# A change to a kernel

A Trainium2 kernel in raw Bass for eight cores. Each change is traced through the code before it is run; then its result is given, and at the end why.

## The inputs

From the reference program:

~~~python
kernel_name = 'mk_prb_d1_jaxref_1024_361a39'
def setup_inputs(seed: int = 0):
    np.random.seed(seed)
    _w = jnp.asarray
    def _L0_attn_setup():
        import jax, jax.numpy as jnp
        import numpy as np
        D_MODEL = 1024
        D_STATE = 128
        BATCH = 8
        SEQ = 4096
        key = jax.random.key(seed)
        ks = jax.random.split(key, 10)
        s = 0.1
        return {'x': jax.random.normal(ks[0], (BATCH, SEQ, D_MODEL), dtype=jnp.float32), 'Wi': jax.random.normal(ks[1], (D_STATE, D_MODEL), dtype=jnp.float32) * 0.02, 'bi': jnp.zeros((D_STATE,), dtype=jnp.float32), 'Ws': jax.random.normal(ks[2], (D_STATE, D_MODEL), dtype=jnp.float32) * 0.02, 'bs': jnp.zeros((D_STATE,), dtype=jnp.float32), 'Wo': jax.random.normal(ks[3], (D_MODEL, D_STATE), dtype=jnp.float32) * 0.02, 'bo': jnp.zeros((D_MODEL,), dtype=jnp.float32), 'A': jax.random.normal(ks[4], (D_STATE, D_STATE), dtype=jnp.float32) * s, 'B': jax.random.normal(ks[5], (D_STATE, D_STATE), dtype=jnp.float32) * s, 'C': jax.random.normal(ks[6], (D_STATE, D_STATE), dtype=jnp.float32) * s}
    _L0_attn_in = _L0_attn_setup()
    def _L0_ffn_setup():
        import jax, jax.numpy as jnp
        import numpy as np
        B, S, H, E, I, K = (2, 2048, 1024, 8, 1024, 2)
        ALPHA, LIMIT = (1.702, 7.0)
        key = jax.random.key(seed)
        ks = jax.random.split(key, 5)
        sc = 0.02
        return {'hidden_states': jax.random.normal(ks[0], (B, S, H), jnp.float32), 'router_weight': jax.random.normal(ks[1], (H, E), jnp.float32) * sc, 'gate_up_proj': jax.random.normal(ks[2], (E, H, 2 * I), jnp.float32) * sc, 'gate_up_proj_bias': jnp.zeros((E, 2 * I), jnp.float32), 'down_proj': jax.random.normal(ks[3], (E, I, H), jnp.float32) * sc, 'down_proj_bias': jnp.zeros((E, H), jnp.float32)}
    _L0_ffn_in = _L0_ffn_setup()
    _d = {
        "L0_attn_x": _L0_attn_in["x"],
        "L0_attn_Wi": _L0_attn_in["Wi"],
        "L0_attn_bi": _L0_attn_in["bi"],
        "L0_attn_Ws": _L0_attn_in["Ws"],
        "L0_attn_bs": _L0_attn_in["bs"],
        "L0_attn_Wo": _L0_attn_in["Wo"],
        "L0_attn_bo": _L0_attn_in["bo"],
        "L0_attn_A": _L0_attn_in["A"],
        "L0_attn_B": _L0_attn_in["B"],
        "L0_attn_C": _L0_attn_in["C"],
        "L0_ffn_router_weight": _L0_ffn_in["router_weight"],
        "L0_ffn_gate_up_proj": _L0_ffn_in["gate_up_proj"],
        "L0_ffn_gate_up_proj_bias": _L0_ffn_in["gate_up_proj_bias"],
        "L0_ffn_down_proj": _L0_ffn_in["down_proj"],
        "L0_ffn_down_proj_bias": _L0_ffn_in["down_proj_bias"],
    }
    _x0 = _d["L0_attn_x"]
    _d["L0_attn_x"] = jax.random.normal(jax.random.fold_in(jax.random.key(seed), 1), (2, 8192, 1024), dtype=_x0.dtype)
    del _x0
    return _d
~~~

## The kernel

This version passes the check below. Parts that the changes do not touch are left out, as marked.

~~~python
import numpy as np
import concourse.bass as bass
import concourse.mybir as mybir
from contextlib import ExitStack
from concourse.bass_utils import run_bass_kernel_spmd
F32 = mybir.dt.float32
BF16 = mybir.dt.bfloat16
I32 = mybir.dt.int32
U32 = mybir.dt.uint32
AX = mybir.AxisListType.X
ALU = mybir.AluOpType
ACT = mybir.ActivationFunctionType
DM = 1024
NTOK = 2048
W = 128
LCH = 32
NCH = NTOK // LCH
WCH = 96
WOFF = W - WCH
NSTEP = WCH + LCH
TW = W + NTOK
NDC = DM // 128
NT = NTOK // 128
NEXP = 8
NI = 1024
EPS = 1e-5
ALPHA = 1.702
LIMIT = 7.0
NB = 39
GR = 3
NG = NB // GR
NR = 3
GUS = 2 * NI * NDC
GH = GUS // 2
DNS = NI * NDC
BIG = 4096.0
UNITS = 9
PRE = (8, 4, 4, 4)
NPRE = sum(PRE)
YS_S = UNITS * (NG - 1) + 1
W11_S = YS_S + 4
TURNS = (0, 1, 2, 3, 4, 6, 5, 7, 8)
class Count:
    def __init__(self, engine):
        self.engine = engine
        self.values = {}
    def inc(self, ins, sem):
        self.values[sem.name] = self.values.get(sem.name, 0) + 1
        ins.then_inc(sem, 1)
        return sem, self.values[sem.name]
    def after(self, mark):
        self.engine.wait_ge(mark[0], mark[1])
def build_nc():
    nc = bass.Bass("TRN2", target_bir_lowering=False)
    def din(name, shape):
        return nc.dram_tensor(name, shape, F32, kind="ExternalInput").ap()
# ... lines 57 to 65 left out
    d_WoT = din("WoT", [128, DM])
# ... lines 67 to 72 left out
    d_rc = din("consts", [128, 192])
    d_W0 = din("W0", [NEXP * 128, GUS // 2])
    d_W1 = din("W1", [NEXP * 128, GUS // 2])
    d_Wd = din("Wd", [NEXP * 128, DNS])
    d_y = nc.dram_tensor("y", [NTOK, DM], F32, kind="ExternalOutput").ap()
    d_z = nc.dram_tensor("z", [NB * 128, DM], BF16, kind="Internal").ap()
    d_xn = nc.dram_tensor("xn", [NTOK, DM], BF16, kind="Internal").ap()
    d_gub = nc.dram_tensor("gub", [3, 128, 128], BF16, kind="Internal").ap()
    d_bo = nc.dram_tensor("bo3", [3, 128, 8], BF16, kind="Internal").ap()
    wgu_at = -(-nc.sbuf_base // 32) * 32
    wd_at = wgu_at + 2 * NR * GUS
    with ExitStack() as es:
        def sb(name, shape, dt):
            return es.enter_context(nc.sbuf_tensor(name, shape, dt))
        def ps(name, shape, dt):
            return es.enter_context(nc.psum_tensor(name, shape, dt))
        def sem(name):
            return es.enter_context(nc.semaphore(name))
        wgu = sb("wgu", [128, NR * GUS], BF16)
        wd = sb("wd", [128, NR * DNS], BF16)
        xg = sb("xg", [128, GR, DM], BF16)
        mix = sb("mix", [128, 13 * 512], BF16)
        actT = sb("actT", [128, GR, DM], BF16)
        zbuf = sb("zbuf", [128, 3, DM], BF16)
        SPb = sb("SPb", [128, 1 + TW], BF16)
        Dt = sb("Dt", [128, TW + LCH], BF16)
        G = sb("G", [128, NTOK], BF16)
# ... lines 100 to 105 left out
        sI32 = sb("sI32", [128, 128], F32)
        sWoT = sb("sWoT", [128, DM], BF16)
        sWr = sb("sWr", [128, NDC, 8], BF16)
        sbi = sb("sbi", [128, 1], F32)
        sbs = sb("sbs", [128, 1], F32)
        brow = sb("brow", [128, 2 * NI], BF16)
        sdm = sb("sdm", [128, 1], F32)
        bpart = sb("bpart", [128, 3, 136], BF16)
        stri = sb("stri", [128, 2, 128], BF16)
        ones = sb("ones", [128, 128], BF16)
        rc = sb("rc", [128, 192], F32)
        bn = sb("bn", [128, 4, 2, 6], F32)
        mv = sb("mv", [128, 4, 2], F32)
        sd = sb("sd", [128, 4, 2], F32)
        epst = sb("epst", [128, 1], F32)
        ohm = sb("ohm", [128, NT, 8], BF16)
        wtm = sb("wtm", [128, NT, 11], F32)
        vals = sb("vals", [128, 2, NT, 4], BF16)
        gidx = sb("gidx", [128, NB], U32)
        zidx = sb("zidx", [128, 2, NT], U32)
        wsl = sb("wsl", [128, NB], F32)
        rgt = sb("rgt", [128, 2, NB], U32)
        ohe = sb("ohe", [128, NB], BF16)
        lx0 = sb("lx0", [128, NG, NR], U32)
        lxd = sb("lxd", [128, NG, NR], U32)
        pgu = [ps("pg0", [128, 512], F32), ps("pu0", [128, 512], F32),
               ps("pg1", [128, 512], F32), ps("pu1", [128, 512], F32)]
        py = [ps("py0", [128, 512], F32), ps("py1", [128, 512], F32)]
        ptr = ps("ptr", [128, 1024], BF16)
        pch = ps("pch", [128, 512], F32)
        xln = wgu[:, GUS:3 * GUS].bitcast(F32)
        xwt = G[:].bitcast(F32)
        xfm = wd[:, DNS:2 * DNS].rearrange("p (t d f) -> p t d f", d=NDC, f=128)
        u_bf = wd[:, 2 * DNS:2 * DNS + TW]
        tmp = wd[:, 2 * DNS + TW:3 * DNS].bitcast(F32)
        tmpi = wd[:, 2 * DNS + TW:3 * DNS].bitcast(I32)
        def tm(lo, shape, of=tmp):
            n = 1
            for k in shape:
                n *= k
            names = "abc"[:len(shape)]
            flat = of[:, lo:lo + n]
            if len(shape) == 1:
                return flat
            return flat.rearrange("p (%s) -> p %s" % (" ".join(names), " ".join(names)),
                                  **{x: k for x, k in zip(names, shape)})
        r8 = [tm(128 * i, [NT, 8]) for i in range(3)]
# ... lines 153 to 158 left out
        sloti = tm(928, [2, NT], tmpi)
        ex8 = tm(960, [4, 16])
        cmpk = tm(1024, [8, 15])
        fj = tm(1152, [4, NB])
        ge = tm(1312, [NB, 9])
        li24 = tm(1664, [NB, 8])
        pm_sb = tm(1984, [2, NB, 2])
        gexp = tm(2144, [NG, 9])
        gev = tm(2272, [NG, 9])
        lis = tm(2400, [NG, NR])
        bsrc = tm(2144, [136])
        brest = tm(2304, [136])
        el_g = [mix[:, 512 * i:512 * (i + 1)] for i in range(2)]
        el_s = [mix[:, 512 * i:512 * (i + 1)] for i in range(2, 4)]
        el_u = [mix[:, 512 * i:512 * (i + 1)] for i in range(4, 7)]
        xT = mix[:, 3584:3584 + GR * DM].rearrange("p (i f) -> p i f", f=DM)
        ohp = mix[:, 0:4096].rearrange("p (k t f) -> p k t f", k=2, f=128)
        eqb = mix[:, 4096:4096 + 32 * NB].rearrange("p (i b) -> p i b", b=NB)
        rmap = wgu[:, 2 * GUS + GH:2 * GUS + GH + 32 * NB * 4].rearrange("p (w i b v) -> p w i b v", w=2, b=NB, v=2)
        sWiT = actT[:, 0].rearrange("p (d f) -> p d f", f=128)
        sWsT = actT[:, 1].rearrange("p (d f) -> p d f", f=128)
        sdbo = brow[0:11, 0:DM]
        sgub = brow[32:56, :]
        ys_bf = SPb[:, 0:NTOK]
        w11 = Dt[0:11, 0:NTOK]
        Dl = Dt[:, 0:TW].rearrange("p (l c) -> p l c", c=TW // LCH)
        pxt = [ptr[:], py[1][:].bitcast(BF16)]
        plog = pgu[3][:, 0:128].rearrange("p (t e) -> p t e", e=8)
        prank = py[0][:, 0:128].rearrange("p (t e) -> p t e", e=8)
        ptot = py[0][:, 128:256].rearrange("p (t e) -> p t e", e=8)
        pmap = pgu[2][:, 0:NB * 4].rearrange("p (w b v) -> p w b v", w=2, v=2)
        def XN(t):
            if t == NT:
                return xg[:, 0]
            return wgu[:, t * DM:(t + 1) * DM] if t < 8 else wd[:, (t - 8) * DM:(t - 7) * DM]
        def XR(t):
            at = (t // 4) * GUS + (t % 4) * 2 * DM if t < 12 else GH + (t - 12) * 2 * DM
            return wgu[:, at:at + 2 * DM].bitcast(F32)
        def ZR(t, k):
            at = (1 + t % 8 // 4) * GUS + GH + (t % 4 * 2 + k) * DM
            return wgu[:, at:at + DM]
        def X(t):
            return xwt if t == NT else xln[:, t * DM:(t + 1) * DM]
        s_eye = sem("s_eye")
        s_wr = sem("s_wr")
        s_proj = sem("s_proj")
        s_const = sem("s_const")
        s_late = sem("s_late")
        s_db = sem("s_db")
        s_x = [sem("s_x%d" % i) for i in range(NT + 1)]
        s_bsrc = sem("s_bsrc")
        s_bout = sem("s_bout")
        s_bias = sem("s_bias")
        s_xnd = [sem("s_xnd%d" % i) for i in range(2)]
        s_w0 = sem("s_w0")
        s_w1 = sem("s_w1")
        s_wd = sem("s_wd")
        s_l0 = sem("s_l0")
        s_l1 = sem("s_l1")
        s_ld = sem("s_ld")
        s_xg = [sem("s_xg%d" % i) for i in range(3)]
        s_z = [sem("s_z%d" % i) for i in range(3)]
        s_zr = [sem("s_zr%d" % i) for i in range(8)]
        s_y = sem("s_y")
        s_xp = sem("s_xp")
        s_xt = sem("s_xt")
        s_mu = sem("s_mu")
        s_ms = sem("s_ms")
        s_md = sem("s_md")
        s_log = sem("s_log")
        s_rank = sem("s_rank")
        s_map = sem("s_map")
        s_gu = sem("s_gu")
        s_ta = sem("s_ta")
        s_dn = sem("s_dn")
        s_tx = sem("s_tx")
        s_mstep = sem("s_mstep")
        s_mw = sem("s_mw")
        s_mys = sem("s_mys")
        s_cmb = sem("s_cmb")
        s_std = sem("s_std")
        s_xfm = sem("s_xfm")
        s_u = sem("s_u")
        s_sp = sem("s_sp")
        s_sigw = sem("s_sigw")
        s_ae = sem("s_ae")
        s_sig = sem("s_sig")
        s_yev = sem("s_yev")
        s_step = sem("s_step")
        s_w11 = sem("s_w11")
        s_ys = sem("s_ys")
        s_v = sem("s_v")
        s_init = sem("s_init")
        s_split = sem("s_split")
        s_var = sem("s_var")
        s_xn = sem("s_xn")
        s_rstd = sem("s_rstd")
        s_D = sem("s_D")
        s_dw = sem("s_dw")
        s_cnt = sem("s_cnt")
        s_ohp = sem("s_ohp")
        s_idx = sem("s_idx")
        s_tab = sem("s_tab")
        s_lx = sem("s_lx")
        s_wtm = sem("s_wtm")
        s_gate = sem("s_gate")
        s_up = sem("s_up")
        s_tw = sem("s_tw")
        s_act = sem("s_act")
        s_xT = sem("s_xT")
        s_state = sem("s_state")
        s_out = sem("s_out")
        block = es.enter_context(nc.Block())
        N_CONST = 7
        XND = 16 * NT // 2
        def normalised(e, t):
            e.wait_ge(s_xp if t % 2 else s_xn, t // 2 + 1)
        @block.gpsimd
        def _(g):
            last_token = g.to_reg(NTOK - 1)
            last_slot = g.to_reg(NB * 128 - 1)
            last_weight = g.to_reg(NEXP * 128 - 1)
            g.dma_start(sI16[:], d_eye).then_inc(s_eye, 16)
            g.dma_start(sWr[:], d_Wr).then_inc(s_wr, 16)
            for dst, src in [(sWiT, d_WiT), (sWsT, d_WsT), (sbi[:], d_bi), (sbs[:], d_bs)]:
                g.dma_start(dst, src).then_inc(s_proj, 16)
            for dst, src in [(sAT[:], d_AT), (sBT[:], d_BT), (sCT[:], d_CT), (sdm[:], d_dmask),
                             (stri[:], d_tri), (rc[:], d_rc), (sI32[:], d_eye)]:
                g.dma_start(dst, src).then_inc(s_const, 16)
            g.wait_ge(s_init, 6)
            g.dma_start(brow[0:8, 0:DM], d_dbr).then_inc(s_db, 16)
            for t in range(1, NT, 2):
                g.wait_ge(s_rstd, t // 2 + 1)
                g.tensor_scalar(XN(t), X(t), mv[:, t % 4, 0:1], sd[:, t % 4, 1:2],
                                ALU.subtract, ALU.mult).then_inc(s_xp, 1)
            g.wait_ge(s_x[NT], 16)
            g.wait_ge(s_xnd[0], XND)
            g.wait_ge(s_xt, NT // 2)
            g.dma_start(wgu[:, 0:GH], d_W0[0:128, :]).then_inc(s_w0, 16)
            g.dma_start(wgu[:, GH:GUS], d_W1[0:128, :]).then_inc(s_w1, 16)
            def gather(j):
                if j == 0:
                    g.wait_ge(s_idx, 2)
                    g.wait_ge(s_xt, NT + 1)
                    g.wait_ge(s_xnd[1], XND)
                if j >= GR:
                    g.wait_ge(s_tx, j - GR + 1)
                g.indirect_dma_start(out=xg[:, j % GR], out_offset=None, in_=d_xn,
                                     in_offset=bass.IndirectOffsetOnAxis(ap=gidx[:, j:j + 1], axis=0),
                                     bounds_check=last_token, oob_is_err=True).then_inc(s_xg[j % GR], 16)
            def load(dst, src, index, k, arrived):
                for place in range(1 if k == 0 else 0, NR):
                    g.indirect_dma_start(out=dst(place), out_offset=None, in_=src,
                                         in_offset=bass.IndirectOffsetOnAxis(ap=index[:, k, place:place + 1], axis=0),
                                         bounds_check=last_weight, oob_is_err=False).then_inc(arrived, 16)
            def load0(k):
                if k == 0:
                    g.wait_ge(s_lx, 1)
                    normalised(g, NT)
                    normalised(g, NT - 1)
                else:
                    g.wait_ge(s_gu, 6 * k - 3)
                load(lambda p: wgu[:, p * GUS:p * GUS + GH], d_W0, lx0, k, s_l0)
            def load1(k):
                if k > 0:
                    g.wait_ge(s_gu, 6 * k)
                load(lambda p: wgu[:, p * GUS + GH:(p + 1) * GUS], d_W1, lx0, k, s_l1)
            def loadd(k):
                if k == 0:
                    g.wait_ge(s_log, NT)
                    g.wait_ge(s_ms, 5)
                    g.wait_ge(s_md, 5)
                    g.wait_ge(s_lx, 2)
                    g.wait_ge(s_wtm, 1)
                else:
                    g.wait_ge(s_dn, 6 * k)
                load(lambda p: wd[:, p * DNS:(p + 1) * DNS], d_Wd, lxd, k, s_ld)
            for i in range(GR):
                gather(i)
            load0(0)
            load1(0)
            g.dma_start(wd[:, 0:DNS], d_Wd[0:128, :]).then_inc(s_wd, 16)
            g.dma_start(sWoT[:], d_WoT).then_inc(s_late, 16)
            loadd(0)
            for k in range(1, NG):
                for i in range(GR):
                    gather(GR * k + i)
                load0(k)
                load1(k)
                loadd(k)
            g.wait_ge(s_gu, 6 * NG)
            for i in range(3):
                g.wait_ge(s_z[i], 16 * NG)
            for i in range(NT):
                if i >= 8:
# ... lines 354 to 359 left out
        def _(s):
            s.dma_start(bsrc, d_bias).then_inc(s_bsrc, 16)
            for t in range(NT):
                s.dma_start(X(t), d_xm[t * 128:(t + 1) * 128, :]).then_inc(s_x[t], 16)
            s.dma_start(X(NT), d_xw[:, :]).then_inc(s_x[NT], 16)
            s.wait_ge(s_split, 3)
            for k in range(3):
                s.dma_start(d_gub[k], bpart[:, k, 0:128]).then_inc(s_bout, 16)
                s.dma_start(d_bo[k], bpart[:, k, 128:136]).then_inc(s_bout, 16)
            s.wait_ge(s_bout, 96)
            s.wait_ge(s_init, 6)
            s.dma_start(sgub, d_gub.rearrange("k (e c) f -> (k e) (c f)", e=8)).then_inc(s_bias, 16)
            s.dma_start(brow[8:11, 0:DM], d_bo.rearrange("k p f -> k (p f)")).then_inc(s_bias, 16)
            def z_out(b):
                s.wait_ge(s_yev, 2 * (b + 1))
                s.dma_start(d_z[b * 128:(b + 1) * 128, :], zbuf[:, b % 3]).then_inc(s_z[b % 3], 16)
            for b in range(NB - GR):
                z_out(b)
            for i in range(NT):
                if i == 0:
                    s.wait_ge(s_gu, 6 * NG - 3)
                if i == 12:
                    s.wait_ge(s_gu, 6 * NG)
                s.dma_start(XR(i), d_xm[i * 128:(i + 1) * 128, :]).then_inc(s_x[i], 16)
            for b in range(NB - GR, NB):
                z_out(b)
            for i in range(NT):
                s.wait_ge(s_out, 2 * (i + 1))
                s.dma_start(d_y[i * 128:(i + 1) * 128, :], XR(i)).then_inc(s_y, 16)
            s.wait_ge(s_y, 16 * NT)
        @block.tensor
        def _(t):
            lowered = t.get_value_cache()
            def load_offset(name, table, top):
                reg = t.alloc_register(name)
                t.reg_load(reg, table)
                return reg, t.snap(reg, donate=True, min_val=0, max_val=2 * top,
                                   guaranteed_mod_val=0, out_of_modulus=1024)
            def ring_matmul(out, lhs, tile, at, value, o, start, stop):
                rhs = tile[:, bass.ds((value + 2 * o) // 2, 512)]
                ins = t.matmul(out, lhs, rhs, start=start, stop=stop, skip_group_check=True)
                t.free_register(lowered.lower(rhs.offset * 2 + at))
                return ins
            def x_transposes(tc):
                normalised(t, tc)
                if tc < 2:
                    t.wait_ge(s_eye, 16)
                else:
                    t.wait_ge(s_xfm, tc - 1)
                for dc in range(NDC):
                    ins = t.transpose(pxt[tc % 2][:, dc * 128:(dc + 1) * 128],
                                      XN(tc)[:, dc * 128:(dc + 1) * 128], sI16[:])
                ins.then_inc(s_xt, 1)
            def logits(tc):
                t.wait_ge(s_xfm, tc + 1)
                if tc == 0:
                    t.wait_ge(s_wr, 16)
                for dc in range(NDC):
                    ins = t.matmul(plog[:, tc, :], xfm[:, tc % 8, dc, :], sWr[:, dc, :],
                                   start=(dc == 0), stop=(dc == NDC - 1), skip_group_check=True)
                ins.then_inc(s_log, 1)
# ... lines 421 to 487 left out
            def token_map(k):
                t.wait_ge(s_ohp, 2 + 2 * k)
                for i in range(k * NT, (k + 1) * NT):
                    ins = t.matmul(pmap[:, 0].rearrange("p b v -> p (b v)"), ohp[:, k, i % NT, :],
                                   rmap[:, 0, i].rearrange("p b v -> p (b v)"),
                                   start=(i == 0), stop=(i == 2 * NT - 1), skip_group_check=True)
                ins.then_inc(s_map, 1)
            def weight_map():
                t.wait_ge(s_ohp, 6)
                for i in range(2 * NT):
                    ins = t.matmul(pmap[:, 1].rearrange("p b v -> p (b v)"), ohp[:, i // NT, i % NT, :],
                                   rmap[:, 1, i].rearrange("p b v -> p (b v)"),
                                   start=(i == 0), stop=(i == 2 * NT - 1), skip_group_check=True)
                ins.then_inc(s_map, 1)
# ... lines 502 to 510 left out
            def bank_free(k, turn):
                if turn > 0 and TURNS[turn - 1] >= 6 and k == NG - 1:
                    turn -= 1
                if turn == 0:
                    t.wait_ge(s_xT, 3 * k + 3)
                elif TURNS[turn - 1] < 6:
                    t.wait_ge(s_ae, 6 * k + TURNS[turn - 1] + 1)
                else:
                    t.wait_ge(s_xT, 3 * (k + 1) + TURNS[turn - 1] - 5)
            def x_group(k, i):
                t.wait_ge(s_xg[i], 16 * (k + 1))
                if k > 0:
                    bank_free(k - 1, TURNS.index(6 + i))
                elif i == 0:
                    t.wait_ge(s_xfm, NT + 1)
                else:
                    t.wait_ge(s_xT, i)
                for q in range(NDC):
                    ins = t.transpose(ptr[:, q * 128:(q + 1) * 128], xg[:, i, q * 128:(q + 1) * 128], sI16[:])
                ins.then_inc(s_tx, 1)
            def act_group(k, u):
                bank_free(k, TURNS.index(u))
                t.wait_ge(s_act, 6 * k + u + 1)
                for q in range(4):
                    ins = t.transpose(ptr[:, q * 128:(q + 1) * 128],
                                      el_u[u % 3][:, q * 128:(q + 1) * 128], sI16[:])
                ins.then_inc(s_ta, 1)
# ... lines 538 to 560 left out
            def combine(n):
                i, h = divmod(n, 2)
                cols = slice(h * 512, (h + 1) * 512)
                if n == 0:
                    t.wait_ge(s_w11, 4)
                    t.wait_ge(s_ys, 4)
                    t.wait_ge(s_late, 16)
                    t.wait_ge(s_up, 6 * NG)
                if n >= 4:
                    t.wait_ge(s_out, n - 3)
# ... lines 571 to 580 left out
            def gate_up(k, u):
# ... lines 582 to 584 left out
                if k == 0:
                    if i == 0:
                        t.wait_ge(s_w1 if h else s_w0, 16)
                    elif i == 1:
                        t.wait_ge(s_l1 if h else s_l0, 32)
                elif i == 0:
                    t.wait_ge(s_l1 if h else s_l0, 16 * (2 + NR * k))
                if h == 0:
                    t.wait_ge(s_xT, j + 1)
# ... lines 594 to 617 left out
            def down(k, i):
                j = GR * k + i
                unit = 6 + i
                if k == 0:
                    if i == 0:
                        t.wait_ge(s_wd, 16)
                    elif i == 1:
                        t.wait_ge(s_ld, 32)
                elif i == 0:
                    t.wait_ge(s_ld, 16 * (2 + NR * k))
                reg, at = load_offset("dn%d" % j, rgt[0:1, 1, j:j + 1], (NR - 1) * DNS)
                for n in range(2):
                    if j > 0:
                        t.wait_ge(s_yev, 2 * j - 1 + n)
                    for ic in range(NDC):
# ... lines 633 to 636 left out
                        if ic == NDC - 1:
                            ins.then_inc(s_dn, 1)
                        if ic == 3 and n == 0:
                            background(k, unit)
                    if n == 0 and i < 2:
                        act_group(k, 4 + i)
                    elif n == (i < 2) and k + 1 < NG:
                        x_group(k + 1, i)
                t.free_register(reg)
# ... lines 646 to 648 left out
            t.wait_ge(s_db, 16)
            for k in range(NG):
                for u in range(6):
                    gate_up(k, u)
# ... lines 653 to 657 left out
        def _(v):
# ... lines 659 to 666 left out
            m_wtm = c.inc(v.memset(wtm[:], 1.0), s_v)
            c.inc(v.memset(ex8, 0.0), s_v)
            m = c.inc(v.memset(smask, 1.0), s_v)
            c.after(m)
            m_mask = c.inc(v.memset(smask[:, :, 0:1], 0.0), s_v)
            def moments(tc):
                b = tc % 4
                v.wait_ge(s_x[tc], 16)
                if tc >= 4:
                    normalised(v, tc - 4)
                c.inc(v.bn_stats(bn[:, b, 0], X(tc)[:, 0:512]), s_v)
                m = c.inc(v.bn_stats(bn[:, b, 1], X(tc)[:, 512:1024]), s_v)
                c.after(m)
                c.inc(v.bn_aggr(mv[:, b], bn[:, b].rearrange("p a s -> p (a s)")), s_var)
            def normalize(tc):
                b = tc % 4
                v.wait_ge(s_std, tc + 1)
                if tc % 2:
                    c.inc(v.reciprocal(sd[:, b, 1:2], sd[:, b, 0:1]), s_rstd)
                    return
                m = c.inc(v.reciprocal(sd[:, b, 1:2], sd[:, b, 0:1]), s_v)
                c.after(m)
                c.inc(v.tensor_scalar(XN(tc), X(tc), mv[:, b, 0:1], sd[:, b, 1:2],
                                      ALU.subtract, ALU.mult), s_xn)
            def split_biases():
                v.wait_ge(s_bsrc, 16)
                m = c.inc(v.tensor_copy(bpart[:, 0], bsrc), s_split)
                c.after(m)
                m = c.inc(v.tensor_sub(brest, bsrc, bpart[:, 0]), s_v)
                c.after(m)
                m = c.inc(v.tensor_copy(bpart[:, 1], brest), s_split)
                c.after(m)
                m = c.inc(v.tensor_sub(bsrc, brest, bpart[:, 1]), s_v)
                c.after(m)
                c.inc(v.tensor_copy(bpart[:, 2], bsrc), s_split)
            split_biases()
            for col in range(NT + 2):
                if col < NT + 1:
                    moments(col)
                if col >= 1:
                    normalize(col - 1)
            down8 = rc[:, 78:86].unsqueeze(1).to_broadcast([128, NT, 8])
            def bc8(a):
                return a.unsqueeze(2).to_broadcast([128, NT, 8])
            def one_hot(k, src, best):
                m = c.inc(v.reduce_max(m12[:, best], src, AX), s_v)
                c.after(m)
                m = c.inc(v.tensor_tensor(r8[1], src, bc8(m12[:, best]), ALU.is_equal), s_v)
                c.after(m)
                m = c.inc(v.tensor_mul(r8[2], r8[1], down8), s_v)
                c.after(m)
                m = c.inc(v.reduce_max(m12[:, 2], r8[2], AX), s_v)
                c.after(m)
                return c.inc(v.tensor_tensor(oh[:, k], r8[2], bc8(m12[:, 2]), ALU.is_equal), s_v)
            v.wait_ge(s_const, 16 * N_CONST)
            v.wait_ge(s_log, NT)
            m = one_hot(0, plog, 0)
            c.after(m)
            m = c.inc(v.scalar_tensor_tensor(r8[0], oh[:, 0], -1e30, plog, ALU.mult, ALU.add), s_v)
            c.after(m)
            m = one_hot(1, r8[0], 1)
# ... lines 728 to 752 left out
            first = ex8[:, 2, 2:10]
            m_first = c.inc(v.tensor_sub(first, ex8[:, 3, 0:8], ex8[:, 1, 0:8]), s_v)
            c.after(m_first)
            m = c.inc(v.scalar_tensor_tensor(r8[1], first.unsqueeze(1).to_broadcast([128, NT, 8]), 128.0,
                                             r8[2], ALU.mult, ALU.add), s_v)
            c.after(m)
            m = c.inc(v.tensor_add(r8[0], r8[1], prank), s_v)
# ... lines 760 to 775 left out
            m = c.inc(v.tensor_sub(slot, slot, slotp), s_v)
            c.inc(v.tensor_copy(vals[:, :, :, 0], rc[:, 158:159].unsqueeze(2).to_broadcast([128, 2, NT])), s_v)
            mw = c.inc(v.tensor_copy(vals[:, :, :, 1], rc[:, 161:177].unsqueeze(1).to_broadcast([128, 2, NT])), s_v)
            c.after(m)
            slot32 = slot.rearrange("p k t -> p (k t)")
            m = c.inc(v.tensor_tensor(eqb, rc[:, 39:78].unsqueeze(1).to_broadcast([128, 32, NB]),
                                      slot32.unsqueeze(2).to_broadcast([128, 32, NB]), ALU.is_equal), s_v)
            c.after(m)
# ... lines 784 to 787 left out
                                      ALU.is_equal), s_ohp)
                sl = slice(k * NT, (k + 1) * NT)
                c.inc(v.tensor_mul(rmap[:, 0, sl], eqb[:, sl].unsqueeze(3).to_broadcast([128, NT, NB, 2]),
                                   vals[:, k, :, 0:2].unsqueeze(2).to_broadcast([128, NT, NB, 2])), s_ohp)
            v.wait_ge(s_sigw, 1)
            mw = c.inc(v.tensor_scalar(wk[:, 1], wk[:, 0], -1.0, 1.0, ALU.mult, ALU.add), s_v)
            c.after(mw)
            mw = c.inc(v.tensor_copy(vals[:, :, :, 2], wk), s_v)
            c.after(mw)
            mw = c.inc(v.tensor_sub(vals[:, :, :, 3], wk, vals[:, :, :, 2]), s_v)
            grp = ex8[:, 0, 0:8]
            old = ex8[:, 3, 0:8]
            sooner = ex8[:, 0, 8:16]
            many = tm(1664, [8, 13])
            m = c.inc(v.tensor_tensor(many, first.unsqueeze(2).to_broadcast([128, 8, 13]),
                                      rc[:, 135:148].unsqueeze(1).to_broadcast([128, 8, 13]), ALU.is_ge), s_v)
            c.after(m)
            m = c.inc(v.reduce_sum(grp, many, AX), s_v)
            c.after(m)
            m = c.inc(v.tensor_tensor(many, ex8[:, 2, 0:8].unsqueeze(2).to_broadcast([128, 8, 13]),
                                      rc[:, 134:147].unsqueeze(1).to_broadcast([128, 8, 13]), ALU.is_gt), s_v)
            c.after(m)
            m_old = c.inc(v.reduce_sum(old, many, AX), s_v)
            v.wait_ge(s_map, 2)
            m = c.inc(v.tensor_copy(pm_sb[:, 0], pmap[:, 0]), s_v)
            c.after(m)
            m = c.inc(v.scalar_tensor_tensor(fj[:, 3], pm_sb[:, 0, :, 1], 128.0, pm_sb[:, 0, :, 0],
                                             ALU.mult, ALU.add), s_v)
            c.after(m)
            c.inc(v.tensor_scalar(gidx[:], fj[:, 3], -1.0, 0.0, ALU.add, ALU.max), s_idx)
            c.after(mw)
            for k in range(2):
                sl = slice(k * NT, (k + 1) * NT)
                c.inc(v.tensor_mul(rmap[:, 1, sl], eqb[:, sl].unsqueeze(3).to_broadcast([128, NT, NB, 2]),
                                   vals[:, k, :, 2:4].unsqueeze(2).to_broadcast([128, NT, NB, 2])), s_ohp)
            iob = rc[:, 0:39]
            m = c.inc(v.tensor_tensor(ge[:, :, 0:8], iob.unsqueeze(2).to_broadcast([128, NB, 8]),
                                      first.unsqueeze(1).to_broadcast([128, NB, 8]), ALU.is_ge), s_v)
# ... lines 826 to 828 left out
            c.after(m_ohe)
            c.inc(v.tensor_scalar(ohe[32:56], fj[32:56, 0], rc[32:56, 160:161], None, ALU.is_equal), s_tab)
            m = c.inc(v.tensor_scalar(fj[:, 1], fj[:, 0], 7.0, None, ALU.is_ge), s_v)
            c.after(m)
            m = c.inc(v.scalar_tensor_tensor(fj[:, 2], fj[:, 0], 4.0, fj[:, 1], ALU.is_ge, ALU.add), s_v)
            c.after(m)
            m = c.inc(v.scalar_tensor_tensor(fj[:, 1], fj[:, 2], -3.0, fj[:, 0], ALU.mult, ALU.add), s_v)
            c.after(m)
            c.inc(v.tensor_scalar(rgt[:, 0], fj[:, 1], -1.0, 2.0 * GUS, ALU.add, ALU.mult), s_tab)
            c.inc(v.tensor_scalar(rgt[:, 1], fj[:, 1], -1.0, 2.0 * DNS, ALU.add, ALU.mult), s_tab)
            def xt_out(k, i):
                v.wait_ge(s_tx, GR * k + i + 1)
                c.inc(v.tensor_copy(xT[:, i], ptr[:]), s_xT)
# ... lines 842 to 845 left out
            xt_out(0, 0)
            def load_index(dst, due):
                m = c.inc(v.tensor_tensor(ex8[:, 1, 0:8], due, old, ALU.max), s_v)
                c.after(m)
                m = c.inc(v.tensor_tensor(gexp, rc[:, 0:NG].unsqueeze(2).to_broadcast([128, NG, 9]),
                                          ex8[:, 1, 0:9].unsqueeze(1).to_broadcast([128, NG, 9]),
                                          ALU.is_equal), s_v)
                c.after(m)
                m = c.inc(v.tensor_mul(gev, gexp, rc[:, 125:134].unsqueeze(1).to_broadcast([128, NG, 9])), s_v)
                c.after(m)
                m = c.inc(v.reduce_sum(lis, gev.rearrange("p b (q s) -> p b s q", s=NR), AX), s_v)
                c.after(m)
                return c.inc(v.tensor_scalar(dst, lis, BIG, None, ALU.add), s_lx)
            c.after(m_old)
            m = c.inc(v.tensor_tensor(sooner, grp, rc[:, 148:156], ALU.subtract), s_v)
            c.after(m)
            m_lx = load_index(lx0[:], sooner)
            xt_out(0, 1)
            def late_tables():
                c.after(m_lx)
                load_index(lxd[:], grp)
                c.after(m_wtm)
                c.inc(v.tensor_mul(r8[0], oh[:, 0], bc8(wk[:, 0])), s_v)
                m = c.inc(v.tensor_mul(r8[1], oh[:, 1], bc8(wk[:, 1])), s_v)
                c.after(m)
                c.inc(v.tensor_add(wtm[:, :, 0:8], r8[0], r8[1]), s_wtm)
            def elementwise(n):
                gt, sg, ut = el_g[n % 2], el_s[n % 2], el_u[n % 3]
                v.wait_ge(s_gu, n + 1)
                if n >= 2:
                    v.wait_ge(s_act, n - 1)
                c.inc(v.tensor_scalar(gt, pgu[2 * (n % 2)][:], LIMIT, None, ALU.min), s_gate)
                if n >= 3:
# ... lines 879 to 883 left out
                c.after(m)
                c.inc(v.scalar_tensor_tensor(ut, ut, 1.0, sg, ALU.add, ALU.mult), s_act)
            for k in range(NG):
                if k == NG - 1:
                    v.wait_ge(s_step, NSTEP)
                    for q in range(4):
# ... lines 890 to 892 left out
                for u in range(6):
                    elementwise(6 * k + u)
                    if k == 0 and u == 0:
                        xt_out(0, 2)
                    elif k == 0 and u == 1:
                        late_tables()
                if k + 1 < NG:
                    for i in range(GR):
                        xt_out(k + 1, i)
            for n in range(2 * NT):
# ... lines 903 to 905 left out
                if h == 0:
                    v.wait_ge(s_x[i], 32)
                c.inc(v.tensor_add(XR(i)[:, cols], pgu[n % 4][:], XR(i)[:, cols]), s_out)
        @block.scalar
        def _(a):
            c = Count(a)
            def std(tc):
                b = tc % 4
                a.wait_ge(s_var, tc + 1)
                if tc == 0:
                    a.wait_ge(s_init, 6)
                if tc >= 4:
                    normalised(a, tc - 4)
                c.inc(a.activation(sd[:, b, 0:1], mv[:, b, 1:2], ACT.Sqrt, bias=epst[:]), s_std)
            def store_xn(tc):
                normalised(a, tc)
                a.dma_start(d_xn[tc * 128:(tc + 1) * 128, :], XN(tc)).then_inc(s_xnd[tc // 8], 16)
            def feature_major(tc):
                a.wait_ge(s_xt, tc + 1)
                if tc >= 8:
                    a.wait_ge(s_log, tc - 7)
                    a.wait_ge(s_ms, tc // 4 - 1)
                c.inc(a.copy(xfm[:, tc % 8], pxt[tc % 2]), s_xfm)
            def u_and_sp(q):
                n = 512 if q < 4 else 128
                c0 = W + 512 * q if q < 4 else 0
                a.wait_ge(s_mu, q + 1)
                c.inc(a.activation(u_bf[:, c0:c0 + n], pgu[0][:, 0:n], ACT.Identity, bias=sbi[:]), s_u)
                a.wait_ge(s_ms, q + 1)
                c.inc(a.activation(SPb[:, 1 + c0:1 + c0 + n], pgu[1][:, 0:n], ACT.Identity, bias=sbs[:]), s_sp)
            for col in range(NT + 3):
                if col < NT + 1:
                    std(col)
                if 1 <= col < NT + 1:
                    store_xn(col - 1)
                if 1 <= col < NT + 2:
                    feature_major(col - 1)
                if col >= 6 and (col - 6) % 4 == 0 and col < NT + 3:
                    u_and_sp((col - 6) // 4)
            u_and_sp(4)
            a.wait_ge(s_dw, 1)
            c.inc(a.activation(wk[:, 0], m12[:, 3], ACT.Sigmoid), s_sigw)
            for q in range(5):
                n = 512 if q < 4 else 128
                c0 = W + 512 * q if q < 4 else 0
                bank = pgu[2 - 2 * (q % 2)]
                a.wait_ge(s_md, q + 1)
                if q < 4:
                    c.inc(a.copy(Dl[:, :, c0 // LCH:(c0 + n) // LCH],
                                 bank[:, 0:n].rearrange("p (c l) -> p l c", l=LCH)), s_D)
                else:
                    c.inc(a.activation(Dl[:, :, 0:n // LCH], bank[:, 0:n].rearrange("p (c l) -> p l c", l=LCH),
                                       ACT.Copy, scale=sdm[:, 0:1]), s_D)
            def chain(n):
                a.wait_ge(s_mstep, n + 1)
                if n < WCH:
                    dst = gw[:, (n % 2) * NCH:(n % 2) * NCH + NCH]
                else:
                    dst = G[:, n - WCH:NTOK:LCH]
                c.inc(a.activation(dst, pch[:, (n % 8) * NCH:(n % 8 + 1) * NCH], ACT.Tanh), s_step)
            for n in range(NPRE):
                chain(n)
            def background(k, unit):
                n = UNITS * k + unit
                if NPRE + n < NSTEP:
                    chain(NPRE + n)
                elif YS_S <= n < W11_S:
                    q = n - YS_S
                    a.wait_ge(s_mys, q + 1)
                    c.inc(a.copy(ys_bf[:, q * 512:(q + 1) * 512], pch[:]), s_ys)
                elif W11_S <= n:
                    q = n - W11_S
                    a.wait_ge(s_mw, q + 1)
                    c.inc(a.copy(w11[:, q * 512:(q + 1) * 512], pch[0:11, :]), s_w11)
            def act_out(k, u):
                i, h = u % GR, u // GR
                a.wait_ge(s_ta, 6 * k + u + 1)
                c.inc(a.copy(actT[:, i, h * 512:(h + 1) * 512], ptr[:, 0:512]), s_ae)
            def sigmoid(n):
                a.wait_ge(s_gate, n + 1)
                c.inc(a.activation(el_s[n % 2], el_g[n % 2], ACT.Sigmoid, scale=ALPHA), s_sig)
            def y_out(b, h):
                a.wait_ge(s_dn, 2 * b + h + 1)
                if b == 0:
                    a.wait_ge(s_idx, 3)
                if b >= 3 and h == 0:
                    a.wait_ge(s_z[b % 3], 16 * (b // 3))
                c.inc(a.activation(zbuf[:, b % 3, h * 512:(h + 1) * 512], py[h][:], ACT.Copy,
                                   scale=wsl[:, b:b + 1]), s_yev)
            for k in range(NG):
                for u in range(6):
                    if u == 0 and k > 0:
                        y_out(GR * k - 1, 1)
                    if u > 0:
# ... lines 1000 to 1003 left out
                for i in range(GR):
                    if i == 0:
                        sigmoid(6 * k + 5)
                    else:
                        y_out(GR * k + i - 1, 1)
                    background(k, 6 + i)
# ... lines 1010 to 1012 left out
            y_out(NB - 1, 1)
    return nc
def constants():
    rc = np.zeros((128, 192), np.float32)
    p = np.arange(128, dtype=np.float32)
    rc[:, 0:39] = np.arange(39)
    rc[:, 39:78] = 128 * np.arange(39)
    rc[:, 78:86] = 8 - np.arange(8)
    rc[:, 86:94] = 1
    rc[:, 94:109] = 128 * np.arange(1, 16)
    for m in range(1, NEXP):
        rc[:, 125 + m] = m * 128 + p - BIG
    rc[:, 134:148] = GR * np.arange(14)
    rc[:, 151:156] = 1
    rc[:, 158] = p + 1
    rc[:, 160] = p % 8 + 1
    rc[:, 161:177] = np.arange(16)
    return rc
def prep_inputs(L0_attn_x, L0_attn_Wi, L0_attn_bi, L0_attn_Ws, L0_attn_bs,
                L0_attn_Wo, L0_attn_bo, L0_attn_A, L0_attn_B, L0_attn_C,
                L0_ffn_router_weight, L0_ffn_gate_up_proj, L0_ffn_gate_up_proj_bias,
                L0_ffn_down_proj, L0_ffn_down_proj_bias):
    f = lambda a: np.ascontiguousarray(np.asarray(a), dtype=np.float32)
    x = f(L0_attn_x).reshape(16384, DM)
    Wi, Ws, Wo = f(L0_attn_Wi), f(L0_attn_Ws), f(L0_attn_Wo)
    A, B, C = f(L0_attn_A), f(L0_attn_B), f(L0_attn_C)
# ... lines 1039 to 1054 left out
    for h in range(2):
        com["W%d" % h] = np.ascontiguousarray(gu[:, :, :, :, h]).reshape(NEXP * 128, GUS // 2)
    com["Wd"] = np.ascontiguousarray(dwn.reshape(NEXP, NDC, 128, DM).transpose(0, 2, 1, 3)).reshape(NEXP * 128, DNS)
    gb = np.concatenate([gub[:, 0::2], gub[:, 1::2]], axis=1)
    com["bias"] = np.concatenate([gb.reshape(128, 128), bo.reshape(128, 8)], axis=1)
    com["dbr"] = np.ascontiguousarray(dwb)
    tri = np.zeros((128, 2, 128), np.float32)
# ... lines 1062 to 1066 left out
    for c in range(8):
# ... lines 1068 to 1070 left out
        if c % 4 == 0:
            m["xw"] = np.zeros((W, DM), np.float32)
            m["dmask"] = np.zeros((128, 1), np.float32)
        else:
# ... lines 1075 to 1079 left out
def kernel(**inputs):
    in_maps = prep_inputs(**inputs)
    if "nc" not in _cache:
        _cache["nc"] = build_nc()
    res = run_bass_kernel_spmd(_cache["nc"], in_maps, core_ids=list(range(8)))
    out = np.concatenate([np.asarray(res.results[c]["y"]) for c in range(8)], axis=0)
    return out.reshape(2, 8192, DM)
~~~

## The check

Each version is built for the chip and then run in the instruction-level simulator with its race detector on. The run must end, and the outputs must be finite and agree with the reference within bounds. A version can fail by a data race, a semaphore race, a deadlock, NaN or inf, wrong values, a read of memory that it has not written, or a refusal by the build. The simulator fills memory that was never written with NaN and refuses most reads of bytes that still belong to an earlier tile.

## Change 1, to the kernel above

~~~diff
--- before.py
+++ after.py
@@ -116,7 +116,7 @@
         rc = sb("rc", [128, 192], F32)
         bn = sb("bn", [128, 4, 2, 6], F32)
         mv = sb("mv", [128, 4, 2], F32)
-        sd = sb("sd", [128, 4, 2], F32)
+        sd = sb("sd", [128, 4, 3], F32)
         epst = sb("epst", [128, 1], F32)
         ohm = sb("ohm", [128, NT, 8], BF16)
         wtm = sb("wtm", [128, NT, 11], F32)
@@ -127,7 +127,6 @@
         rgt = sb("rgt", [128, 2, NB], U32)
         ohe = sb("ohe", [128, NB], BF16)
         lx0 = sb("lx0", [128, NG, NR], U32)
-        lxd = sb("lxd", [128, NG, NR], U32)
         pgu = [ps("pg0", [128, 512], F32), ps("pu0", [128, 512], F32),
                ps("pg1", [128, 512], F32), ps("pu1", [128, 512], F32)]
         py = [ps("py0", [128, 512], F32), ps("py1", [128, 512], F32)]
@@ -188,9 +187,9 @@
         ptot = py[0][:, 128:256].rearrange("p (t e) -> p t e", e=8)
         pmap = pgu[2][:, 0:NB * 4].rearrange("p (w b v) -> p w b v", w=2, v=2)
         def XN(t):
-            if t == NT:
-                return xg[:, 0]
-            return wgu[:, t * DM:(t + 1) * DM] if t < 8 else wd[:, (t - 8) * DM:(t - 7) * DM]
+            if t == NT or t == 0:
+                return xg[:, 0] if t == NT else xg[:, 1]
+            return wgu[:, GUS + 2 * (t - 1) * DM:GUS + (2 * t - 1) * DM]
         def XR(t):
             at = (t // 4) * GUS + (t % 4) * 2 * DM if t < 12 else GH + (t - 12) * 2 * DM
             return wgu[:, at:at + 2 * DM].bitcast(F32)
@@ -220,7 +219,6 @@
         s_z = [sem("s_z%d" % i) for i in range(3)]
         s_zr = [sem("s_zr%d" % i) for i in range(8)]
         s_y = sem("s_y")
-        s_xp = sem("s_xp")
         s_xt = sem("s_xt")
         s_mu = sem("s_mu")
         s_ms = sem("s_ms")
@@ -237,6 +235,7 @@
         s_mys = sem("s_mys")
         s_cmb = sem("s_cmb")
         s_std = sem("s_std")
+        s_xna = sem("s_xna")
         s_xfm = sem("s_xfm")
         s_u = sem("s_u")
         s_sp = sem("s_sp")
@@ -252,7 +251,7 @@
         s_split = sem("s_split")
         s_var = sem("s_var")
         s_xn = sem("s_xn")
-        s_rstd = sem("s_rstd")
+        s_shift = sem("s_shift")
         s_D = sem("s_D")
         s_dw = sem("s_dw")
         s_cnt = sem("s_cnt")
@@ -272,7 +271,7 @@
         N_CONST = 7
         XND = 16 * NT // 2
         def normalised(e, t):
-            e.wait_ge(s_xp if t % 2 else s_xn, t // 2 + 1)
+            e.wait_ge(s_xna if t % 2 else s_xn, t // 2 + 1)
         @block.gpsimd
         def _(g):
             last_token = g.to_reg(NTOK - 1)
@@ -287,19 +286,18 @@
                 g.dma_start(dst, src).then_inc(s_const, 16)
             g.wait_ge(s_init, 6)
             g.dma_start(brow[0:8, 0:DM], d_dbr).then_inc(s_db, 16)
-            for t in range(1, NT, 2):
-                g.wait_ge(s_rstd, t // 2 + 1)
-                g.tensor_scalar(XN(t), X(t), mv[:, t % 4, 0:1], sd[:, t % 4, 1:2],
-                                ALU.subtract, ALU.mult).then_inc(s_xp, 1)
+            g.wait_ge(s_x[8], 16)
+            g.dma_start(wgu[:, 0:GH], d_W0[0:128, :]).then_inc(s_w0, 16)
+            g.wait_ge(s_x[12], 16)
+            g.dma_start(wgu[:, GH:GUS], d_W1[0:128, :]).then_inc(s_w1, 16)
             g.wait_ge(s_x[NT], 16)
-            g.wait_ge(s_xnd[0], XND)
-            g.wait_ge(s_xt, NT // 2)
-            g.dma_start(wgu[:, 0:GH], d_W0[0:128, :]).then_inc(s_w0, 16)
-            g.dma_start(wgu[:, GH:GUS], d_W1[0:128, :]).then_inc(s_w1, 16)
+            g.dma_start(wd[:, 0:DNS], d_Wd[0:128, :]).then_inc(s_wd, 16)
+            g.dma_start(sWoT[:], d_WoT).then_inc(s_late, 16)
             def gather(j):
                 if j == 0:
                     g.wait_ge(s_idx, 2)
                     g.wait_ge(s_xt, NT + 1)
+                    g.wait_ge(s_xnd[0], XND)
                     g.wait_ge(s_xnd[1], XND)
                 if j >= GR:
                     g.wait_ge(s_tx, j - GR + 1)
@@ -328,17 +326,14 @@
                     g.wait_ge(s_log, NT)
                     g.wait_ge(s_ms, 5)
                     g.wait_ge(s_md, 5)
-                    g.wait_ge(s_lx, 2)
                     g.wait_ge(s_wtm, 1)
                 else:
                     g.wait_ge(s_dn, 6 * k)
-                load(lambda p: wd[:, p * DNS:(p + 1) * DNS], d_Wd, lxd, k, s_ld)
+                load(lambda p: wd[:, p * DNS:(p + 1) * DNS], d_Wd, lx0, k, s_ld)
             for i in range(GR):
                 gather(i)
             load0(0)
             load1(0)
-            g.dma_start(wd[:, 0:DNS], d_Wd[0:128, :]).then_inc(s_wd, 16)
-            g.dma_start(sWoT[:], d_WoT).then_inc(s_late, 16)
             loadd(0)
             for k in range(1, NG):
                 for i in range(GR):
@@ -681,13 +676,16 @@
             def normalize(tc):
                 b = tc % 4
                 v.wait_ge(s_std, tc + 1)
+                m = c.inc(v.reciprocal(sd[:, b, 1:2], sd[:, b, 0:1]), s_v)
+                c.after(m)
                 if tc % 2:
-                    c.inc(v.reciprocal(sd[:, b, 1:2], sd[:, b, 0:1]), s_rstd)
-                    return
-                m = c.inc(v.reciprocal(sd[:, b, 1:2], sd[:, b, 0:1]), s_v)
-                c.after(m)
-                c.inc(v.tensor_scalar(XN(tc), X(tc), mv[:, b, 0:1], sd[:, b, 1:2],
-                                      ALU.subtract, ALU.mult), s_xn)
+                    c.inc(v.scalar_tensor_tensor(sd[:, b, 2:3], mv[:, b, 0:1], -1.0, sd[:, b, 1:2],
+                                                 ALU.mult, ALU.mult), s_shift)
+                else:
+                    if tc > 0 and tc < NT:
+                        normalised(v, tc - 1)
+                    c.inc(v.tensor_scalar(XN(tc), X(tc), mv[:, b, 0:1], sd[:, b, 1:2],
+                                          ALU.subtract, ALU.mult), s_xn)
             def split_biases():
                 v.wait_ge(s_bsrc, 16)
                 m = c.inc(v.tensor_copy(bpart[:, 0], bsrc), s_split)
@@ -797,7 +795,6 @@
             mw = c.inc(v.tensor_sub(vals[:, :, :, 3], wk, vals[:, :, :, 2]), s_v)
             grp = ex8[:, 0, 0:8]
             old = ex8[:, 3, 0:8]
-            sooner = ex8[:, 0, 8:16]
             many = tm(1664, [8, 13])
             m = c.inc(v.tensor_tensor(many, first.unsqueeze(2).to_broadcast([128, 8, 13]),
                                       rc[:, 135:148].unsqueeze(1).to_broadcast([128, 8, 13]), ALU.is_ge), s_v)
@@ -857,13 +854,9 @@
                 c.after(m)
                 return c.inc(v.tensor_scalar(dst, lis, BIG, None, ALU.add), s_lx)
             c.after(m_old)
-            m = c.inc(v.tensor_tensor(sooner, grp, rc[:, 148:156], ALU.subtract), s_v)
-            c.after(m)
-            m_lx = load_index(lx0[:], sooner)
+            m_lx = load_index(lx0[:], grp)
             xt_out(0, 1)
             def late_tables():
-                c.after(m_lx)
-                load_index(lxd[:], grp)
                 c.after(m_wtm)
                 c.inc(v.tensor_mul(r8[0], oh[:, 0], bc8(wk[:, 0])), s_v)
                 m = c.inc(v.tensor_mul(r8[1], oh[:, 1], bc8(wk[:, 1])), s_v)
@@ -917,6 +910,11 @@
                 if tc >= 4:
                     normalised(a, tc - 4)
                 c.inc(a.activation(sd[:, b, 0:1], mv[:, b, 1:2], ACT.Sqrt, bias=epst[:]), s_std)
+            def normalize(tc):
+                b = tc % 4
+                a.wait_ge(s_shift, tc // 2 + 1)
+                normalised(a, tc - 1)
+                c.inc(a.activation(XN(tc), X(tc), ACT.Identity, bias=sd[:, b, 2:3], scale=sd[:, b, 1:2]), s_xna)
             def store_xn(tc):
                 normalised(a, tc)
                 a.dma_start(d_xn[tc * 128:(tc + 1) * 128, :], XN(tc)).then_inc(s_xnd[tc // 8], 16)
@@ -937,6 +935,8 @@
                 if col < NT + 1:
                     std(col)
                 if 1 <= col < NT + 1:
+                    if col % 2 == 0:
+                        normalize(col - 1)
                     store_xn(col - 1)
                 if 1 <= col < NT + 2:
                     feature_major(col - 1)
@@ -1023,7 +1023,6 @@
     for m in range(1, NEXP):
         rc[:, 125 + m] = m * 128 + p - BIG
     rc[:, 134:148] = GR * np.arange(14)
-    rc[:, 151:156] = 1
     rc[:, 158] = p + 1
     rc[:, 160] = p % 8 + 1
     rc[:, 161:177] = np.arange(16)
~~~

### Trace

1. Diff, hunk by hunk.
- `sd` grows to [128,4,3]; `lxd` is removed.
- `XN(t)` moves: t=16 is `xg[:, 0]`, t=0 is `xg[:, 1]`, every other t is `wgu[:, GUS+2(t-1)*DM : GUS+(2t-1)*DM]`.
- `s_xp` and `s_rstd` go; `s_xna` and `s_shift` arrive; `normalised` uses `s_xna` for odd t.
- gpsimd: the odd normalisations go; first-expert W0, W1, Wd and `sWoT` load early; `gather(0)` gains the `s_xnd[0]` wait.
- `loadd` uses `lx0` and drops `s_lx >= 2`.
- vector `normalize`: odd tiles write only reciprocal and shift; even tiles wait for the previous tile.
- `sooner` is removed; `lx0` is built from `grp`; `late_tables` loses the `lxd` part.
- scalar: a new `normalize` for odd tiles, called on even columns.
- `rc[:, 151:156] = 1` is removed.

2. Byte map, in bf16 elements of `wgu`. GUS = 16384, GH = 8192. X(t) occupies 16384+2048t to 16384+2048(t+1). New XN(t), 1..15, occupies the first 1024 elements of X(t-1). XN(1) = 16384..17408, XN(8) = 30720..31744, XN(13) = 40960..41984, XN(14) = 43008..44032, XN(15) = 45056..46080.

3. Does XN(t) destroy X(t-1) too early? For odd t, scalar runs `normalised(a, tc - 1)`, an `s_xn` wait that vector raises on the tensor_scalar reading X(t-1). For even t, vector runs `normalised(v, tc - 1)` on `s_xna`. The bn_stats reads come before through `s_var` and `s_std`. The load into X(t-1) was waited for by `v.wait_ge(s_x[tc], 16)`. XN(16) in `xg[:, 0]` needs no such wait. Closed.

4. Can the alternation deadlock? Column 1: vector does moments(1), then normalize(0), which needs `s_std >= 1` from scalar column 0. Column 2: vector does moments(2), then normalize(1), giving `s_shift` 1. Scalar column 2 does std(2), then normalize(1) needing `s_shift >= 1` and `s_xn >= 1`; both are there. Vector column 3, normalize(2), needs `s_std >= 3` and `s_xna >= 1`, both from scalar column 2, whose preceding feature_major(0) needs only tile 0. Column 16: scalar std(16) needs `s_var >= 17` from moments(16), which needs tile 12; normalize(15) needs `s_shift >= 8` and `s_xn >= 8`. Vector column 17, normalize(16), needs `s_std >= 17`. No cycle in the printed lines; the middle of `u_and_sp`'s producers on tensor is left out.

5. Are the `sd` and `mv` slots reused safely? Slot b is rewritten for tc+4. `moments(tc+4)` waits `normalised(v, tc)` before bn_aggr, and std(tc+4) waits `normalised(a, tc)`. For odd tc, `s_xna` rises after scalar has read `sd[:, b, 1:3]`. Closed.

6. Are the new operands legal and right? `scalar_tensor_tensor` gives (mean * -1) * rstd in [128,1] SBUF fp32. ACTIVATE computes func(scale*in + bias), with [128,1] pointers allowed per the Trainium skill's ScalarE page, so Identity gives x*rstd - mean*rstd. `sd[:, b, 2:3]` follows the reciprocal through `c.after(m)`. Values agree.

7. Are the early weight loads safe? wgu[0:16384] held XN(0..7) before and now holds no printed early tenant; X begins at 16384. wd[0:DNS] held XN(8..15) before; xfm begins at DNS and tmp beyond 2*DNS. `sWoT` is its own tensor. `s_w0`, `s_w1`, `s_wd` and `s_late` keep one increment of 16 each. Closed.

8. Does `lx0` from `grp` still serve gate and up weights? due = max(grp, old). `gate_up` waits `16 * (2 + NR * k)` at i == 0; loads after group k number 2 + 3k, so a load issued in its own group arrives before use. `old` keeps a slot's previous expert intact, the rule `lxd` used. `loadd(0)` follows `load0(0)` on the same queue, which waited `s_lx >= 1`; only one increment remains, and no printed wait asks for two. The 151:156 constants have no printed reader left. Closed.

9. Who else uses the bytes where XN now lives? `gather(0)` waits `s_xt >= 17` and both `s_xnd` before writing `xg`, and load0 and load1 follow it on gpsimd. So weights into places 1 and 2, and XN(0) and XN(16) in `xg`, are protected.

10. `rmap` is another tenant: it starts at 2*GUS+GH = 40960 and has 32*39*4 = 4992 elements, ending at 45952. `rmap[:, 0]` is 40960..43456; `rmap[:, 1]` is 43456..45952. Row 0 overlaps XN(13) fully and XN(14) from 43008; row 1 overlaps the rest of XN(14) and XN(15) from 45056 to 45952. Before the change only X(12..14) sat there, read by engines alone; XN(13..15) were in wd.

11. Who reads XN(13..15)? The transposes, and `a.dma_start(d_xn[tc * 128:(tc + 1) * 128, :], XN(tc)).then_inc(s_xnd[tc // 8], 16)`. The transposes precede `s_xt`, `s_xfm`, the logits and `v.wait_ge(s_log, NT)`, so vector is ordered after them. Is it ordered after the DMA's read? Its only completion signal is `s_xnd[1]`, whose printed waiter is gpsimd inside `gather(0)`.

12. Does that wait reach vector indirectly? `gather(0)` first waits `s_idx >= 2`. gidx, one of the `s_idx` increments, is computed after `v.wait_ge(s_map, 2)`; token_map(1) waits `s_ohp >= 4`, which includes both `rmap[:, 0]` products. gpsimd therefore meets `s_xnd[1]` with no printed increment from it back to vector ahead of `v.tensor_mul(rmap[:, 0, sl], ...)`. Scalar issues the DMA and moves on; its later `s_xfm` and `s_sigw` show only that the DMA was issued. The Trainium skill's DMA page says the completion semaphore, at its full increment, is the ordering a kernel author has.

13. Could a left-out line close it? Vector lines 728 to 752, 760 to 775 and 784 to 787 are unseen and unchanged. The printed program shows no vector wait on `s_xnd`, and the old layout gave none a purpose. On the printed lines the store's reads of XN(13), XN(14) and XN(15) are unordered with the `rmap` writes.

14. Would it corrupt in practice? Long routing work lies between, so stored values are probably intact; wrong values are less likely than the detector's report. Space shrinks by 140 bytes per partition (156 removed, 16 added), so the build is not at risk.

15. Weighing: the normalisation hand-over, slot reuse, early loads and index merge hold. The fault met first is vector writing `rmap[:, 0]` over XN(13) and XN(14) while nothing printed orders the d_xn stores before it. It is a missing order on every schedule, so a data race is forecast; the remaining doubt is an unseen vector wait.

Verdict before the run: it fails with a data race (chance of passing: 14 in 100).

### Result

The version failed with a data race.

~~~text
RaceCondition: Single-core race (core 0)
WRITE(wgu) without proper synchronization with prior op READ(wgu) that updates s_xnd1 to 96, but this WRITE only waited on s_xnd1 >= 0. The prior op is SDMA packets on HWDGE queue of Activation (qActDynamicHW) engines 0,1,2,3,4,5,6,7,8,9,10,11,12,13,14,15 (#13 on engine 0).
Prior Instruction I-10026 : ACT DMACopy out=[dt.bfloat16@xn_set+1703936:[[1024, 128], [1, 1024]]] in=[dt.bfloat16@wgu_set+40960:[[49152, 128], [1, 1024]]] queue=qActDynamicHW mode=Copy oob_is_err=True cce_op=AluOpType.bypass single_packet=False ant_dge_precooked=True  update:S[s_xnd1]+=16
Current Instruction I-8894 : DVE TensorTensor out=[dt.bfloat16@wgu_set+40960:[[49152, 128], [1, 1248]]] in=[dt.bfloat16@mix_set+4096:[[6656, 128], [1, 624], [0, 2]], dt.bfloat16@vals_set:[[128, 128], [4, 16], [0, 39], [1, 2]]] op=AluOpType.mult  update:S[s_ohp]++1
~~~

## Trying a fix

Steps 10 to 12 found it. I-10026 is the store of XN(13), at wgu 40960; it brings s_xnd1 to 96. I-8894 is the first rmap[:, 0] product. Vector needs XND, 128, before that product, which also covers XN(14), XN(15) and rmap[:, 1].

~~~diff
--- before.py
+++ after.py
@@ -776,4 +776,5 @@
             mw = c.inc(v.tensor_copy(vals[:, :, :, 1], rc[:, 161:177].unsqueeze(1).to_broadcast([128, 2, NT])), s_v)
             c.after(m)
+            v.wait_ge(s_xnd[1], XND)
             slot32 = slot.rearrange("p k t -> p (k t)")
             m = c.inc(v.tensor_tensor(eqb, rc[:, 39:78].unsqueeze(1).to_broadcast([128, 32, NB]),
~~~

Eight stores, tiles 8 to 15, add 16 each, so 128 means that every source in the second half has been read; both rmap rows are written later on vector. Scalar issues these stores from normalised tiles, and vector has finished all its normalisation before it waits, so no cycle appears. No space or count changes. The weight loads already follow both s_xnd waits on gpsimd. What remains is a fault in the merged index or in left-out lines. Chance of passing: 85 in 100.

The patched version passed the check.

The run confirms that the wait closes the reported race, and the check found no second fault behind it; the patched version was not run on a chip. The patch cures the fault and keeps the whole change. It gives up overlap: the `eqb` comparison, which does not touch those bytes, and what follows on vector now wait for the stores of tiles 8 to 15. The forecast's "The weight loads already follow both s_xnd waits" is false: the first-expert loads come before them, on bytes that hold no XN.

## Why change 1 failed

The rule, from the Trainium skill's DMA page, is that the completion semaphore, at its full increment, is the ordering a kernel author has; here that full completion count is what vector's overwrite had to be ordered after, since the DMA reads its source until then. A wait that gpsimd makes on that count does not hold vector. In the kernel before the change XN(13) to XN(15) lay in `wd`, away from `rmap`. A chip could be harmed too: a late read would store routing products into `d_xn`, from which tokens are gathered. Actual corruption is not run.

The trace in hindsight. The forecast before the run was right, and steps 10 to 12 decided it. The patched version bears them out: one vector wait on `s_xnd[1]` was enough.

Step 10's "only X(12..14) sat there" holds only for the tenants before `rmap`: place 2's `load1` weights and some `ZR` rows use that range later. Step 4's "needs only tile 0" is false: `x_transposes(0)` also waits on `s_eye`.

Step 7's range is loose: of `wgu[0:16384]`, XN(0..7) filled only 0..8192, eight tiles of 1024. Step 13 rested on left-out vector lines, and the message settles that doubt with `s_xnd1 >= 0`. Step 14's "probably intact" was a guess; the message reports an order and no values.

To carry over. When a change moves a buffer that a DMA reads onto bytes reused later, compute the overlap with each later tenant and check that its writer is ordered after the DMA's full completion count, since waits on compute readers, or by another engine that passes no signal on to the writer, do not supply that.
